# A change to a kernel

A Trainium2 kernel in raw Bass. Each change is traced through the code before it is run; then its result is given, and at the end why.

## The inputs

From the reference program:

~~~python
kernel_name = 'mk_gnn_preln_d2_gnn_r64_27f813'
~~~

The reference program's inputs, by name, type and shape:

~~~text
x: float32 [256, 1024]
src: int32 [8448]
dst: int32 [8448]
edge_weight: float32 [8448]
L0_gnn_W_hh: float32 [2048, 1024]
L0_gnn_b_hh: float32 [1024]
L0_gnn_W_oo: float32 [2048, 1024]
L0_gnn_b_oo: float32 [1024]
L0_gnn_W_ho: float32 [2048, 1024]
L0_gnn_b_ho: float32 [1024]
L0_gnn_W_a: float32 [1024, 1]
L0_gnn_b_a: float32 [1]
L0_gnn_W_hn: float32 [2048, 1024]
L0_gnn_b_hn: float32 [1024]
L0_gnn_W_on: float32 [2048, 1024]
L0_gnn_b_on: float32 [1024]
L1_gnn_bias: float32 [1024]
~~~

## The kernel

This version passes the check below. Parts that the changes do not touch are left out, as marked.

~~~python
import concourse.bass as bass
from concourse import mybir
from contextlib import ExitStack
P = 128
N = 256
NT = N // P
D = 1024
KC = D // P
HALF = 512
# ... lines 10 to 43 stand in the diff
    AX = mybir.AxisListType
    h_rows = nc.dram_tensor("h_rows", (N, D), f32, kind="Internal").ap()
    p_ho = nc.dram_tensor("p_ho", (N, D), f32, kind="Internal").ap()
    q_ho = nc.dram_tensor("q_ho", (N, D), f32, kind="Internal").ap()
    p_oo = nc.dram_tensor("p_oo", (N, D), f32, kind="Internal").ap()
    q_oo = nc.dram_tensor("q_oo", (N, D), f32, kind="Internal").ap()
    by_tile = lambda t: t.rearrange("(a p) d -> p a d", p=P)
    ctx = ExitStack()
    with ctx:
        sb = lambda name, shape, dt: ctx.enter_context(nc.sbuf_tensor(name, shape, dt))
        pb = lambda name, shape, dt: ctx.enter_context(nc.psum_tensor(name, shape, dt))
        sem = lambda name: ctx.enter_context(nc.semaphore(name))
        def shared(*makes):
# ... lines 57 to 72 stand in the diff
        wa = sb("wa", [P, D], f32)
        biases = sb("biases", [LOW0 + 32, D], f32r)
        selr = sb("selr", [LOW0 + 32, BIASES], f32r)
        ids = sb("ids", [P, ET, 2], i32)
# ... lines 77 to 90 stand in the diff
        mv = sb("mv", [P, NT, 2], f32)
        sd = sb("sd", [P, NT], f32)
        rs = sb("rs", [P, NT], f32)
# ... lines 94 to 130 stand in the diff
        s_idf = sem("ids_as_float")
        s_hst, s_hg = sem("h_stored"), [sem("hsrc_in"), sem("hdst_in")]
        s_tab = [sem("p_ho_stored"), sem("q_ho_stored"), sem("p_oo_stored"), sem("q_oo_stored")]
        s_gp = [sem(f"p_rows{i}") for i in range(NP)]
        s_gq = [sem(f"q_rows{i}") for i in range(NQ)]
        s_sum, s_used = sem("rows_added"), sem("rows_used")
        s_v = sem("vector_step")
        s_h, s_hT, s_hTc, s_hTl, s_hTf = sem("h_made"), sem("hT_made"), sem("hT_high"), sem("hT_low"), sem("hT_copied")
# ... lines 139 to 158 stand in the diff
        def _(sp):
            for t in range(NT):
                sp.dma_start(xs[:, t, :], by_tile(x)[:, t, :]).then_inc(s_x[t], 16)
            def load(q):
                sp.dma_start(W[:, q % WSLOTS, :], weights[q * P:(q + 1) * P, :]).then_inc(s_w[q % WSLOTS], 16)
            sp.dma_start(ids[:, :, :], edge_ids).then_inc(s_ids, 16)
# ... lines 165 to 181 left out
            sp.wait_ge(s_tab[2], 16)
            sp.dma_start(x1[:, :, :], by_tile(x)).then_inc(s_xlo, 16)
            for n, t in enumerate(TAIL):
                sp.wait_ge(s_ylo, n + 1)
                sp.dma_start(by_tile(out)[:, t, N:D], x1[:, t, N:D]).then_inc(s_out, 16)
            for n, t in enumerate(TAIL):
                sp.wait_ge(s_o, n + 1)
                sp.dma_start(by_tile(out)[:, t, 0:N], x1[:, t, 0:N]).then_inc(s_out, 16)
# ... lines 190 to 207 stand in the diff
                                    pattern=[[-1, P]], channel_multiplier=1)
            nc.gpsimd.affine_select(out=sel[:, :], in_=sel[:, :], compare_op=ALU.not_equal, fill=1.0, base=0,
                                    pattern=[[-1, BIASES]], channel_multiplier=1).then_inc(s_pool, 1)
            pool.wait_ge(s_pool, 4)
            nc.gpsimd.affine_select(out=sel[:, :], in_=sel[:, :], compare_op=ALU.not_equal, fill=1.0, base=-LOW0,
                                    pattern=[[-1, BIASES]], channel_multiplier=1).then_inc(s_const, 1)
            pool.wait_ge(s_ids, 16)
            nc.gpsimd.tensor_copy(idf[:, :, :], ids[:, :, :]).then_inc(s_idf, 1)
# ... lines 216 to 253 left out
        def _(act):
# ... lines 255 to 272 left out
            def evac(jobs, table):
                act.wait_ge(s_wused, jobs)
                for b in range(2 * NT):
                    nc.scalar.copy(T[:, table, b // 2, b % 2 * HALF:(b % 2 + 1) * HALF], psG[:, b, :]
                                   ).then_inc(s_evac, 1)
            def store(copied, table, dram, stored):
                act.wait_ge(s_evac, copied)
                act.dma_start(by_tile(dram), T[:, table, :, :]).then_inc(stored, 16)
# ... lines 281 to 300 left out
            for r in range(4):
                highs(KC + 4 + r, KC + 5 + r)
                act.wait_ge(s_hsT, r + 1)
                nc.scalar.copy(hsT[:, r // 2, 4 * (r % 2):4 * (r % 2) + 4, :],
# ... lines 305 to 359 stand in the diff
                nc.scalar.copy(AT[:, j, :], psB[:, j, 0:N]).then_inc(s_ATc, 1)
            for n, t in enumerate(TAIL):
                act.wait_ge(s_st2, n + 1)
                nc.scalar.activation(sd[:, t:t + 1], mv[:, t, 1:2], ACT.Sqrt, bias=epst[:, 0:1]).then_inc(s_sd2, 1)
                act.wait_ge(s_nb2, n + 1)
                nc.scalar.activation(h2[:, t, :], x1[:, t, 0:N], ACT.Relu, bias=nb[:, t:t + 1],
                                     scale=rs[:, t:t + 1]).then_inc(s_h2, 1)
# ... lines 367 to 370 left out
        def _(dve):
            steps = [0]
            def mark(ins):
                steps[0] += 1
                ins.then_inc(s_v, 1)
                return steps[0]
            def chain(ins):
                dve.wait_ge(s_v, mark(ins))
# ... lines 379 to 387 left out
            nc.vector.scalar_tensor_tensor(out=nb[:, :], in0=mv[:, :, 0], scalar=-1.0, in1=rs[:, :],
                                           op0=ALU.mult, op1=ALU.mult).then_inc(s_nb, 1)
            def low(q):
# ... lines 391 to 401 stand in the diff
                nc.vector.tensor_tensor(hTl[:, 2 * b:2 * b + 2, :], hT_banks[b].rearrange("p (k n) -> p k n", n=N),
                                        hTh[:, 2 * b:2 * b + 2, :].bitcast(f32), ALU.subtract).then_inc(s_hTl, 1)
            for q in range(4, KC):
                low(q)
            dve.wait_ge(s_bh, 2)
            low_rows = slice(LOW0, LOW0 + 32)
            nc.vector.tensor_tensor(biases[low_rows, :], brow[low_rows, :], biases[low_rows, :].bitcast(f32),
# ... lines 409 to 565 stand in the diff
                nc.vector.tensor_scalar(A[:, c, :], A[:, c, :], den[:, c:c + 1], None, ALU.mult).then_inc(s_alpha, 1)
            dve.wait_ge(s_lb, 16)
            dve.wait_ge(s_xlo, 16)
            for n, t in enumerate(TAIL):
                for half in range(2):
                    cols = slice(half * HALF, (half + 1) * HALF)
                    dve.wait_ge(s_up, 2 * n + half + 1)
# ... lines 573 to 578 left out
                nc.vector.scalar_tensor_tensor(out=nb[:, t:t + 1], in0=mv[:, t, 0:1], scalar=-1.0,
                                               in1=rs[:, t:t + 1], op0=ALU.mult, op1=ALU.mult).then_inc(s_nb2, 1)
            for n, t in enumerate(TAIL):
                nc.vector.tensor_tensor(x1[:, t, N:D], x1[:, t, N:D], brep[:, N:D], ALU.add).then_inc(s_ylo, 1)
                dve.wait_ge(s_h2, n + 1)
                chain(nc.vector.tensor_tensor(x1[:, t, 0:N], x1[:, t, 0:N], brep[:, 0:N], ALU.add))
            for n, t in enumerate(TAIL):
                dve.wait_ge(s_y, n + 1)
# ... lines 587 to 603 stand in the diff
                    if b == 0:
                        pe.wait_ge(s_h, t + 1)
                    for i in range(2):
                        k = 2 * b + i
                        last = nc.tensor.transpose(hT_banks[b][:, (2 * i + t) * P:(2 * i + t + 1) * P],
# ... lines 609 to 614 stand in the diff
            def split_chunk(q, k, opened, copied):
                pe.wait_ge(s_lo, q + 1)
# ... lines 617 to 627 left out
                ins.then_inc(s_wused, 1)
            def bias(row, rows, bank, copied):
                for half in range(2):
                    free(bank + half, copied)
                    nc.tensor.matmul(psG[rows, bank + half, :],
                                     selr[:, row:row + 1].broadcast_to((LOW0 + 32, rows.stop - rows.start)),
# ... lines 634 to 655 stand in the diff
                        pe.wait_ge(s_hg[r // 2], 16)
                    if r >= 2:
                        pe.wait_ge(s_hsTc, r - 1)
                    for q in range(4):
                        kk = 4 * (r % 2) + q
                        last = nc.tensor.transpose(psB[:, r % 2, q * P:(q + 1) * P],
                                                   hs[:, r // 2, kk * P:(kk + 1) * P], ident[:, :])
# ... lines 663 to 668 stand in the diff
                for k in range(KC):
                    q = SPLIT + c * KC + k
                    chunk_in(q)
                    for half in range(2):
                        last = nc.tensor.matmul(psG[:, half, :], hsT[:, c, k, :],
# ... lines 674 to 716 stand in the diff
                    q = SPLIT + HH + j
                    s = q % WSLOTS
                    chunk_in(q)
                    if u == 0 and k == 0:
                        pe.wait_ge(s_hh, 1)
                        pe.wait_ge(s_evac, 8)
                    if u == 1 and k == 0:
                        for t in range(NT):
                            bias(4, everyone, 2 * t, 8)
                    for t in range(NT):
                        for half in range(2):
                            if u > 1 and k == 0:
                                free(2 * t + half, 4 + 4 * u)
                            last = nc.tensor.matmul(psG[:, 2 * t + half, :], hT[:, k, t * P:(t + 1) * P],
                                                    W[:, s, half * HALF:(half + 1) * HALF],
                                                    start=u != 1 and k == 0, stop=k == KC - 1, skip_group_check=True)
                    last.then_inc(s_wused, 1)
                    return
                q = SPLIT + HH + PLAIN + 2 * k
                on, hn = q % WSLOTS, (q + 1) % WSLOTS
                if k == 0:
                    for t in range(NT):
                        bias(3, everyone, 2 * t, 20)
                    bias(2, slice(0, NH), 0, 20)
                chunk_in(q)
                for half in range(2):
                    nc.tensor.matmul(psG[:, 2 + half, :], hT[:, k, P:N], W[:, on, half * HALF:(half + 1) * HALF],
                                     start=False, stop=False, skip_group_check=True)
                chunk_in(q + 1)
                for half in range(2):
                    cols = slice(half * HALF, (half + 1) * HALF)
                    nc.tensor.matmul(psG[0:NH, half, :], hT[:, k, 0:NH], W[:, hn, cols],
                                     start=False, stop=False, skip_group_check=True)
# ... lines 750 to 788 stand in the diff
                    last = nc.tensor.transpose(psB[:, j, c * P:(c + 1) * P], A[:, c, j * P:(j + 1) * P], ident[:, :])
                last.then_inc(s_AT, 1)
# ... lines 791 to 812 left out
def kernel(**inputs):
# ... lines 814 to 817 left out
    D_ = 1024
    top = lambda w: a[f"L0_gnn_W_{w}"][:D_]
    bot = lambda w: a[f"L0_gnn_W_{w}"][D_:]
    cols = lambda v: v.reshape(-1, 128).T
    both = np.stack([top("on").reshape(-1, 128, D_), top("hn").reshape(-1, 128, D_)], axis=1).reshape(-1, D_)
# ... lines 823 to 829 stand in the diff
        "bias_rows": np.ascontiguousarray(np.stack([a[f"L0_gnn_b_{w}"] for w in ("ho", "hh", "hn", "on", "oo")])),
        "w_a": np.ascontiguousarray(a["L0_gnn_W_a"].reshape(1, -1)),
# ... lines 832 to 839 left out
~~~

## The check

Each version is built for the chip and then run in the instruction-level simulator with its race detector on. The run must end, and the outputs must be finite and agree with the reference within bounds. A version can fail by a data race, a semaphore race, a deadlock, NaN or inf, wrong values, a read of memory that it has not written, or a refusal by the build. The simulator fills memory that was never written with NaN and refuses most reads of bytes that still belong to an earlier tile. The race detector takes semaphore waits and drains, with what follows from them, as order. Queue order serves between TensorE's matmuls and transposes, except in the row-tile case below; on another engine it does not order a compute instruction's write after an earlier compute instruction's read, whatever the distance. It also counts as data races, when nothing orders them, two engines on one PSUM bank and 32-partition quadrant, reads included; two matmuls from different row tiles of one tiling mode into one bank and quadrant; and two Pool instructions in which different Q7 cores both read or both write the same 16 partitions, the cores being counted from each operand's start partition. A wait on an engine's compute instruction covers its earlier compute instructions. Most reads of SBUF or PSUM bytes last written under another tensor's name are refused, padding included.

## Change 1, to the kernel above

~~~diff
--- before.py
+++ after.py
@@ -10,34 +10,49 @@
 E = 8448
 ET = E // P
 NH = 64
-GT = 6
-GROUPS = ET // GT
 OO_TILES = 5
-MIXED = 8
-TILE0 = [1 + OO_TILES + GT * g for g in range(MIXED)] + [0] + [1 + OO_TILES + GT * g for g in range(MIXED, GROUPS - 1)]
-GATHERED = [t for g in range(GROUPS) for t in range(TILE0[g], TILE0[g] + GT) if t != 0]
+BEFORE_OO = 48
+HO = list(range(1 + OO_TILES, ET))
+OO = list(range(1, 1 + OO_TILES))
+LOT = 3
+HH_LOT = 2
+def lots():
+    end = len(HO) - LOT
+    parts = [HO[i:i + LOT] for i in range(0, BEFORE_OO, LOT)] + [OO[:LOT], OO[LOT:]]
+    parts += [HO[i:i + LOT] for i in range(BEFORE_OO, end, LOT)] + [HO[end:end + 2], HO[end + 2:]]
+    parts.insert(HH_LOT, [0])
+    return parts
+LOTS = lots()
+NLOTS = len(LOTS)
+EARLY = list(range(1 + OO_TILES))
+ENTRY = [len(EARLY) + sum(map(len, LOTS[:g])) for g in range(NLOTS + 1)]
+COUNTED = EARLY + [t for lot in LOTS for t in lot if t > OO_TILES]
+NTH = {t: i for i, t in enumerate(COUNTED)}
+LTH = {t: i for i, t in enumerate(t for lot in LOTS for t in lot)}
+LAST_OO = [OO[-1] in lot for lot in LOTS].index(True)
+GATHERED = [t for lot in LOTS for t in lot if t != 0]
 PLACE = {t: i for i, t in enumerate(GATHERED)}
 WSLOTS = 4
-NP = 11
-NQ = 12
-RING = 3
+NP = 12
+NQ = 8
+RING = 9
+WRING = 6
+LRING = 6
 SPLIT = 2 * KC
 HH = 2 * KC
 PLAIN = 4 * KC
 JOBS = 5 * KC
 CHUNKS = SPLIT + HH + PLAIN + 2 * KC
-PRE = 4
-STEP = 4
+JOBS_IN = [0] * (HH_LOT + 1) + [2] * (JOBS // 2) + [0] * (NLOTS - HH_LOT - 1 - JOBS // 2)
 BIASES = 5
 LOW0 = 32
 NEG = -3.0e38
 EPS = 1e-5
 TAIL = (1, 0)
-FAN_FIRST = 4
 def uses_before(q):
     gone = q - WSLOTS
     return gone + 1 if gone < SPLIT + HH + PLAIN else SPLIT + HH + PLAIN + (gone - SPLIT - HH - PLAIN) // 2 + 1
-def gnn_block(nc, x, edge_ids, dst_row, edge_w, weights, bias_rows, w_a, b_a, l1_bias, out):
+def gnn_block(nc, x, edge_ids, edge_w, weights, bias_rows, w_a, b_a, l1_bias, out):
     f32, f32r, bf16, i32 = mybir.dt.float32, mybir.dt.float32r, mybir.dt.bfloat16, mybir.dt.int32
     ALU = mybir.AluOpType
     ACT = mybir.ActivationFunctionType
@@ -57,16 +72,19 @@
             with ExitStack() as part:
                 return [part.enter_context(nc.sbuf_tensor(*m)) for m in makes]
         _, hsT = shared(("t_low", [P, 2, NT, D], f32), ("hsT", [P, 2, KC, P], f32))
+        _, inv_few = shared(("t_one", [P, NT, D], f32), ("inv_few", [P, 2, NT, N], f32))
         x1, AT, Wd, h2, h2T = shared(("x1", [P, NT, D], f32), ("AT", [P, NT, N], f32), ("Wd", [P, NT, N], f32),
                                      ("h2", [P, NT, N], f32), ("h2T", [P, NT, N], f32))
         T = sb("T", [P, 4, NT, D], f32)
-        brep, ohs_end, ohd_end = shared(("brep", [P, D], f32), ("ohs_end", [P, GT, N], bf16),
-                                        ("ohd_end", [P, GT, N], f32r))
+        brep, inv, off, Z, Ex = shared(("brep", [P, D], f32), ("inv", [P, NT, N], f32), ("off", [P, NT, N], f32),
+                                       ("Z", [P, NT, N], f32), ("Ex", [P, NT, N], f32))
         W = sb("W", [P, WSLOTS, D], f32)
         hT = sb("hT", [P, KC, N], f32)
         Wh, Wl, hTh, hTl = shared(("Wh", [P, WSLOTS, D], f32r), ("Wl", [P, WSLOTS, D], f32r),
                                   ("hTh", [P, KC, N], f32r), ("hTl", [P, KC, N], f32r))
         Gq = sb("Gq", [P, NQ, D], f32)
+        RW = sb("RW", [P, WRING, 2, N], f32r)
+        RL = sb("RL", [P, LRING, 2, N], f32r)
         xs, h = shared(("xs", [P, NT, D], f32), ("h", [P, NT, D], f32))
         _, hs = shared(("gp_low", [P, NP - 2, D], f32), ("hs", [P, 2, D], f32))
         Gp = sb("Gp", [P, NP, D], f32)
@@ -77,14 +95,9 @@
         idf = sb("idf", [P, ET, 2], f32)
         ewh = sb("ewh", [P, ET], f32r)
         ewl = sb("ewl", [P, ET], f32r)
-        dstb = sb("dstb", [P, E], bf16)
-        brow, ew, one = shared(("brow", [LOW0 + 32, D], f32), ("ew", [P, ET], f32), ("one", [1, P], bf16))
-        eqT = sb("eqT", [P, 2, NT, GT * P], bf16)
-        negm = sb("negm", [P, NT, GT * P], bf16)
         sel = sb("sel", [LOW0 + 32, BIASES], f32)
         ident = sb("ident", [P, P], f32)
         iota = sb("iota", [P, N], f32)
-        pid = sb("pid", [P, NT], f32)
         zero = sb("zero", [P, HALF], bf16)
         bar = sb("bar", [P, 1], f32)
         st = sb("st", [P, NT, 2, 6], f32)
@@ -94,37 +107,30 @@
         nb = sb("nb", [P, NT], f32)
         epst = sb("epst", [P, 1], f32)
         warm = sb("warm", [P, 1], f32)
-        lg = sb("lg", [P, 2, GT], f32)
-        lg0 = sb("lg0", [P, 1], f32)
+        lg = sb("lg", [P, 2, LOT], f32)
+        lgh = sb("lgh", [P, 2, LOT], f32r)
+        lgl = sb("lgl", [P, 2, LOT], f32r)
+        brow, ew = shared(("brow", [LOW0 + 32, D], f32), ("ew", [P, ET], f32))
+        few = sb("few", [P, 2, NT, N], f32)
+        L_few = sb("L_few", [P, 2, NT, N], f32)
         mx = sb("mx", [P, 2, NT], f32)
-        mres = sb("mres", [P, 2, NT], f32)
-        msp = sb("msp", [P, NT, 3], bf16)
-        mg = sb("mg", [P, GT], f32)
-        ed = sb("ed", [P, 2, GT + NT], f32)
-        ex = sb("ex", [P, 2, GT + NT], f32)
-        exh = sb("exh", [P, 2, GT], f32r)
-        exl = sb("exl", [P, 2, GT], f32r)
+        nm = sb("nm", [P, 2, NT], f32)
+        ed = sb("ed", [P, NT], f32)
+        fall = sb("fall", [P, NT], f32)
         ohd = sb("ohd", [P, RING, N], f32r)
-        ohs = sb("ohs", [P, RING, N], bf16)
-        R = sb("R", [P, RING, 4, N], f32r)
+        ohs = sb("ohs", [P, RING, N], f32r)
         A = sb("A", [P, NT, N], f32)
         den = sb("den", [P, NT], f32)
         psG = pb("psG", [P, 4, HALF], f32)
         psB = pb("psB", [P, 2, HALF], f32)
         psA = pb("psA", [P, NT, N], f32)
         psW = pb("psW", [P, NT, N], f32)
-        end_place = lambda i, part: R[:, i // 2, 2 * (i % 2) + part, :]
-        psM = psB[:, 0, GT // 2 * P:GT // 2 * P + 3 * GT]
-        rowsB = psB[:, :, 0:GT // 2 * P]
+        psC = psB[:, 0, :].rearrange("p (c n) -> p c n", n=N)
+        psF = psB[:, 1, :].rearrange("p (c n) -> p c n", n=N)
         whole = lambda ps: ps[:, :, :].rearrange("p c n -> p (c n)")
         hT_banks = [psB[:, 0, :], psB[:, 1, :], whole(psA), whole(psW)]
-        fan = [slice(c, min(c + HALF, E)) for c in range(0, E, HALF)]
-        def fan_bank(m):
-            bank = psG[:, m, :] if m < FAN_FIRST else whole(psA)
-            return bank[:, 0:fan[m].stop - fan[m].start]
-        s_one, s_fan, s_fanc = sem("ones_made"), sem("dst_fanned"), sem("dst_copied")
         s_x = [sem(f"x_in{t}") for t in range(NT)]
-        s_ids, s_ew, s_wa, s_small, s_dstb = map(sem, ("ids_in", "ew_in", "wa_in", "small_in", "dstb_in"))
+        s_ids, s_ew, s_wa, s_small = map(sem, ("ids_in", "ew_in", "wa_in", "small_in"))
         s_w = [sem(f"w_in{i}") for i in range(WSLOTS)]
         s_hi, s_lo, s_wused = sem("w_high_made"), sem("w_low_made"), sem("w_used")
         s_lb, s_const, s_eps, s_pool = sem("l1_bias_in"), sem("const_made"), sem("eps_made"), sem("pool_step")
@@ -139,20 +145,19 @@
         s_hsT, s_hsTc = sem("hsT_made"), sem("hsT_copied")
         s_evac = sem("unit_copied")
         s_ewh, s_bh, s_bl = sem("weights_high"), sem("biases_high"), sem("biases_low")
-        s_hh = sem("hh_logit")
-        s_lg, s_bc, s_m, s_mg = sem("logits_ready"), sem("logit_rows"), sem("max_ready"), sem("edge_max")
-        s_ed, s_ex, s_exs = sem("exp_in"), sem("exp_out"), sem("exp_split")
-        s_ohs, s_oh, s_prod, s_ohu = sem("src_onehot"), sem("dst_onehot"), sem("src_products"), sem("onehot_used")
-        s_oh_end, s_prod_end, s_end = sem("end_onehots"), sem("end_products"), sem("end_used")
-        s_acc, s_alpha = sem("group_added"), sem("A_over_den")
+        s_hh, s_split = sem("hh_logit"), sem("logits_split")
+        s_ohs, s_ohd = sem("src_onehot"), sem("dst_onehot")
+        s_wprod, s_lprod = sem("weight_products"), sem("logit_products")
+        s_counted, s_placed = sem("edges_counted"), sem("logits_placed")
+        s_few, s_Lfew = sem("few_counts_copied"), sem("few_logits_copied")
+        s_ef, s_exf = sem("few_exp_in"), sem("few_exp_out")
+        s_ed, s_ex, s_fall = sem("exp_in"), sem("exp_out"), sem("max_fall_out")
+        s_alpha = sem("A_over_den")
         s_xlo, s_ylo = sem("x_again"), sem("tail_columns_ready")
         s_AT, s_ATc, s_up = sem("AT_made"), sem("AT_copied"), sem("update_made")
         s_Wd, s_st2, s_sd2, s_nb2, s_h2 = sem("Wd_copied"), sem("var2"), sem("std2"), sem("norm2"), sem("h2_made")
         s_h2T, s_h2Tc, s_y, s_o, s_out = sem("h2T_made"), sem("h2T_copied"), sem("y_made"), sem("out_ready"), sem("out_stored")
         s_var, s_sd, s_nb = sem("var1"), sem("std1"), sem("norm1")
-        s_ind = sem("onehotT_ready")
-        RUN = GT * (GROUPS - 1)
-        LAST = GROUPS - 1
         ALL_JOBS = SPLIT + HH + JOBS
         block = ctx.enter_context(nc.Block())
         @block.sync
@@ -190,18 +195,12 @@
             sp.wait_ge(s_out, 16 * 2 * NT)
         @block.gpsimd
         def _(pool):
-            pool.dma_start(dstb[0:1, :], dst_row).then_inc(s_dstb, 16)
-            nc.gpsimd.memset(one[:, :], 1.0).then_inc(s_one, 1)
             nc.gpsimd.memset(epst[:, :], EPS).then_inc(s_eps, 1)
             nc.gpsimd.memset(ident[:, :], 0.0).then_inc(s_pool, 1)
             nc.gpsimd.memset(sel[:, :], 0.0).then_inc(s_pool, 1)
             nc.gpsimd.memset(brow[:, :], 0.0).then_inc(s_pool, 1)
             nc.gpsimd.memset(zero[:, :], 0.0)
-            nc.gpsimd.memset(A[:, :, :], 0.0)
-            nc.gpsimd.memset(mx[:, 1, :], NEG)
             nc.gpsimd.iota(iota[:, :], pattern=[[1, N]], base=0, channel_multiplier=0,
-                           allow_small_or_imprecise_dtypes=True)
-            nc.gpsimd.iota(pid[:, :], pattern=[[P, NT]], base=0, channel_multiplier=1,
                            allow_small_or_imprecise_dtypes=True)
             pool.wait_ge(s_pool, 3)
             nc.gpsimd.affine_select(out=ident[:, :], in_=ident[:, :], compare_op=ALU.not_equal, fill=1.0, base=0,
@@ -305,55 +304,64 @@
                                psB[:, r % 2, :].rearrange("p (k e) -> p k e", e=P)).then_inc(s_hsTc, 1)
             evac(2 * KC, 1)
             store(8, 1, q_ho, s_tab[1])
-            def product(n, tile, par, k, parts, source):
-                col = slice(tile, tile + 1)
-                factors = [exh[:, par, k:k + 1], exl[:, par, k:k + 1], ewh[:, col], ewl[:, col]]
-                for i in parts:
-                    last = nc.scalar.activation(R[:, n % RING, i, :], source, ACT.Copy, scale=factors[i].bitcast(f32))
-                last.then_inc(s_prod, 1)
-            def products(g, k0, k1):
-                for k in range(k0, k1):
-                    n = GT * g + k
-                    act.wait_ge(s_ohs, n + 1)
-                    if k == 0:
-                        act.wait_ge(s_exs, g + 1)
-                    product(n, TILE0[g] + k, g % 2, k, range(4), ohs[:, n % RING, :])
-            def exps(g):
-                act.wait_ge(s_ed, g + 1)
-                nc.scalar.activation(ex[:, g % 2, :], ed[:, g % 2, :], ACT.Exp).then_inc(s_ex, 1)
-            exps(0)
-            for g in range(LAST):
-                products(g, 0, 4)
-                if g + 1 < LAST:
-                    exps(g + 1)
-                products(g, 4, GT)
-                if g == 0:
-                    act.wait_ge(s_tab[0], 16)
-                    evac(SPLIT + HH + KC, 0)
-                    store(12, 0, p_oo, s_tab[2])
-                elif g == 2:
-                    act.wait_ge(s_tab[1], 16)
-                    evac(SPLIT + HH + 2 * KC, 1)
-                    store(16, 1, q_oo, s_tab[3])
-                elif g == 4:
-                    evac(SPLIT + HH + 3 * KC, 2)
-                elif g == 6:
-                    evac(SPLIT + HH + 4 * KC, 3)
-            for k in range(GT):
-                act.wait_ge(s_oh_end, k + 1)
-                act.wait_ge(s_ohu, RUN + k - RING + 1)
-                product(RUN + k, TILE0[LAST] + k, LAST % 2, k, (2, 3), ohs_end[:, k, :])
-            exps(LAST)
-            act.wait_ge(s_exs, GROUPS)
-            for k in range(GT):
-                act.wait_ge(s_ohu, RUN + GT)
-                for part, val in enumerate((exh, exl)):
-                    last = nc.scalar.activation(end_place(k, part), ohs_end[:, k, :], ACT.Copy,
-                                                scale=val[:, LAST % 2, k:k + 1].bitcast(f32))
-                last.then_inc(s_prod_end, 1)
+            def weight_products(first, tiles):
+                for i, t in enumerate(tiles):
+                    w = NTH[t]
+                    act.wait_ge(s_ohs, first + i + 1)
+                    if w >= WRING:
+                        act.wait_ge(s_counted, w - WRING + 1)
+                    for half, val in enumerate((ewh, ewl)):
+                        last = nc.scalar.activation(RW[:, w % WRING, half, :], ohs[:, (first + i) % RING, :].bitcast(f32),
+                                                    ACT.Copy, scale=val[:, t:t + 1].bitcast(f32))
+                    last.then_inc(s_wprod, 1)
+            def logit_products(g):
+                act.wait_ge(s_split, g + 1)
+                for i, t in enumerate(LOTS[g]):
+                    n = LTH[t]
+                    if n >= LRING:
+                        act.wait_ge(s_placed, n - LRING + 1)
+                    for half, val in enumerate((lgh, lgl)):
+                        last = nc.scalar.activation(RL[:, n % LRING, half, :],
+                                                    ohs[:, (ENTRY[g] + i) % RING, :].bitcast(f32), ACT.Copy,
+                                                    scale=val[:, g % 2, i:i + 1].bitcast(f32))
+                    last.then_inc(s_lprod, 1)
+            def lot_weights(g):
+                if LOTS[g][0] > OO_TILES:
+                    weight_products(ENTRY[g], LOTS[g])
+            weight_products(0, EARLY)
+            for kind, seen in enumerate((1, len(EARLY))):
+                act.wait_ge(s_counted, seen)
+                nc.scalar.copy(few[:, kind, :, :], psC).then_inc(s_few, 1)
+            lot_weights(0)
+            done = 0
+            for g in range(NLOTS):
+                if g + 1 < NLOTS:
+                    lot_weights(g + 1)
+                logit_products(g)
+                if g == HH_LOT or g == LAST_OO:
+                    act.wait_ge(s_placed, LTH[LOTS[g][-1]] + 1)
+                    nc.scalar.copy(L_few[:, g // LAST_OO, :, :], psF).then_inc(s_Lfew, 1)
+                done += JOBS_IN[g]
+                if g - LAST_OO == 2:
+                    act.wait_ge(s_ef, 1)
+                    for c in range(NT):
+                        nc.scalar.activation(L_few[:, :, c, :], L_few[:, :, c, :], ACT.Exp, bias=nm[:, 0, c:c + 1]
+                                             ).then_inc(s_exf, 1)
+                if JOBS_IN[g] and done % KC == 0 and done < JOBS:
+                    u = done // KC - 1
+                    if u < 2:
+                        act.wait_ge(s_tab[u], 16)
+                    evac(SPLIT + HH + done, u)
+                    if u < 2:
+                        store(12 + 4 * u, u, (p_oo, q_oo)[u], s_tab[2 + u])
+            act.wait_ge(s_tab[3], 16)
+            act.wait_ge(s_ed, 1)
+            for c in range(NT):
+                nc.scalar.activation(Ex[:, c, :], Z[:, c, :], ACT.Exp, bias=nm[:, 1, c:c + 1]).then_inc(s_ex, 1)
+            act.wait_ge(s_ed, 2)
+            nc.scalar.activation(fall[:, :], ed[:, :], ACT.Exp).then_inc(s_fall, 1)
             nc.scalar.activation(warm[:, :], epst[:, :], ACT.Sqrt)
-            act.wait_ge(s_tab[3], 16)
-            act.wait_ge(s_ohu, RUN + GT)
+            act.wait_ge(s_counted, ET)
             nc.scalar.copy(Wd[:, :, :], psW[:, :, :]).then_inc(s_Wd, 1)
             for j in range(NT):
                 act.wait_ge(s_AT, j + 1)
@@ -391,11 +399,6 @@
                 dve.wait_ge(s_hi, q + 1)
                 nc.vector.tensor_tensor(Wl[:, q % WSLOTS, :], W[:, q % WSLOTS, :], Wh[:, q % WSLOTS, :].bitcast(f32),
                                         ALU.subtract).then_inc(s_lo, 1)
-            def fan_copy(m):
-                dve.wait_ge(s_fan, m + 1)
-                nc.vector.tensor_copy(dstb[:, fan[m]], fan_bank(m)).then_inc(s_fanc, 1)
-            for m in range(FAN_FIRST):
-                fan_copy(m)
             for b in range(4):
                 low(b)
                 dve.wait_ge(s_hTc, b + 1)
@@ -409,157 +412,118 @@
                                     ALU.subtract).then_inc(s_bl, 1)
             for k in range(KC):
                 low(KC + k)
-                fan_copy(FAN_FIRST + k)
-            for m in range(FAN_FIRST + KC, len(fan)):
-                fan_copy(m)
             dve.wait_ge(s_ewh, 1)
             chain(nc.vector.tensor_tensor(ewl[:, :], ew[:, :], ewh[:, :].bitcast(f32), ALU.subtract))
-            dve.wait_ge(s_fanc, len(fan))
             dve.wait_ge(s_wa, 16)
             dve.wait_ge(s_small, 48)
             dve.wait_ge(s_const, 1)
             dve.wait_ge(s_idf, 1)
             def onehot(n, tile):
-                if n >= RING:
-                    dve.wait_ge(s_ohu, n + 1 - RING)
+                if RING <= n < RING + len(EARLY):
+                    dve.wait_ge(s_counted, n + 1 - RING)
+                elif n >= RING:
+                    dve.wait_ge(s_placed, n + 1 - RING - len(EARLY))
                 nc.vector.tensor_scalar(ohs[:, n % RING, :], iota[:, :], idf[:, tile, 0:1], None, ALU.is_equal
                                         ).then_inc(s_ohs, 1)
                 nc.vector.tensor_scalar(ohd[:, n % RING, :], iota[:, :], idf[:, tile, 1:2], None, ALU.is_equal
-                                        ).then_inc(s_oh, 1)
+                                        ).then_inc(s_ohd, 1)
             def total(i):
                 dve.wait_ge(s_gp[i % NP], 16 * (i // NP + 1))
                 dve.wait_ge(s_gq[i % NQ], 16 * (i // NQ + 1))
                 nc.vector.tensor_tensor(Gp[:, i % NP, :], Gp[:, i % NP, :], Gq[:, i % NQ, :], ALU.add).then_inc(s_sum, 1)
-            def logit(i, par, k):
+            def logit(i, col):
                 dve.wait_ge(s_sum, i + 1)
                 nc.vector.scalar_tensor_tensor(out=Gp[:, i % NP, :], in0=Gp[:, i % NP, :], scalar=0.0, in1=wa[:, :],
-                                               op0=ALU.max, op1=ALU.mult, accum_out=lg[:, par, k:k + 1]
-                                               ).then_inc(s_used, 1)
-            def sums(g, k0, k1):
-                for k in range(k0, k1):
-                    if TILE0[g] + k:
-                        total(PLACE[TILE0[g] + k])
-            def rows(g, k0, k1):
-                for k in range(k0, k1):
-                    if TILE0[g] + k:
-                        logit(PLACE[TILE0[g] + k], g % 2, k)
+                                               op0=ALU.max, op1=ALU.mult, accum_out=col).then_inc(s_used, 1)
+            def hh_logit(col):
+                dve.wait_ge(s_wused, SPLIT + HH)
+                both = psG[:, 0:2, :].rearrange("p b d -> p (b d)")
+                nc.vector.scalar_tensor_tensor(out=both, in0=both, scalar=0.0, in1=wa[:, :], op0=ALU.max, op1=ALU.mult,
+                                               accum_out=col).then_inc(s_hh, 1)
+            def lot_onehots(g, k0, k1):
+                if g < NLOTS:
+                    for k in range(k0, min(k1, len(LOTS[g]))):
+                        onehot(ENTRY[g] + k, LOTS[g][k])
+            def lot_start(g):
+                if g < NLOTS and LOTS[g][0]:
+                    total(PLACE[LOTS[g][0]])
+            def lot_logits(g):
+                for k, t in enumerate(LOTS[g]):
+                    if t and k:
+                        total(PLACE[t])
+                    lot_onehots(g + 1, k, k + 1 if k + 1 < len(LOTS[g]) else LOT)
+                    col = lg[:, g % 2, k:k + 1]
+                    if t:
+                        logit(PLACE[t], col)
                     else:
-                        chain(nc.vector.tensor_copy(lg[:, g % 2, k:k + 1], lg0[:, :]))
-            def logits(g):
-                dve.wait_ge(s_used, PLACE[TILE0[g] + GT - 1] + 1)
-                nc.vector.tensor_scalar(lg[:, g % 2, :], lg[:, g % 2, :], bar[:, 0:1], None, ALU.add).then_inc(s_lg, 1)
-            def running_max(g):
-                par = g % 2
-                dsts = dstb[:, TILE0[g] * P:(TILE0[g] + GT) * P]
+                        hh_logit(col)
+            def lot_split(g):
+                size = len(LOTS[g])
+                if LOTS[g][0]:
+                    dve.wait_ge(s_used, PLACE[LOTS[g][-1]] + 1)
+                else:
+                    dve.wait_ge(s_hh, 1)
+                if g >= 2:
+                    dve.wait_ge(s_lprod, LTH[LOTS[g - 2][-1]] + 1)
+                chain(nc.vector.tensor_scalar(lgh[:, g % 2, 0:size], lg[:, g % 2, 0:size], bar[:, 0:1], None, ALU.add))
+                nc.vector.scalar_tensor_tensor(out=lgl[:, g % 2, 0:size], in0=lg[:, g % 2, 0:size], scalar=bar[:, 0:1],
+                                               in1=lgh[:, g % 2, 0:size].bitcast(f32), op0=ALU.add, op1=ALU.subtract
+                                               ).then_inc(s_split, 1)
+            def few_max():
+                dve.wait_ge(s_tab[3], 16)
+                dve.wait_ge(s_few, 2)
+                chain(nc.vector.tensor_scalar(inv_few[:, :, :, :], few[:, :, :, :], 1.0, None, ALU.max))
+                chain(nc.vector.reciprocal(inv_few[:, :, :, :], inv_few[:, :, :, :]))
+                dve.wait_ge(s_Lfew, 2)
+                chain(nc.vector.tensor_tensor(L_few[:, :, :, :], L_few[:, :, :, :], inv_few[:, :, :, :], ALU.mult))
+                chain(nc.vector.tensor_scalar(inv_few[:, :, :, :], few[:, :, :, :], 0.5, NEG, ALU.is_lt, ALU.mult))
+                chain(nc.vector.tensor_tensor(L_few[:, :, :, :], L_few[:, :, :, :], inv_few[:, :, :, :], ALU.add))
                 for c in range(NT):
-                    nc.vector.tensor_scalar(eqT[:, par, c, :], dsts, pid[:, c:c + 1], None, ALU.is_equal
-                                            ).then_inc(s_ind, 1)
-                    masked = mark(nc.vector.tensor_scalar(negm[:, c, :], dsts, pid[:, c:c + 1], NEG, ALU.not_equal,
-                                                          ALU.mult))
-                dve.wait_ge(s_v, masked)
-                dve.wait_ge(s_bc, g + 1)
-                for c in range(NT):
-                    largest = mark(nc.vector.tensor_tensor_reduce(
-                        out=negm[:, c, :].rearrange("p (a e) -> p a e", a=2), in0=rowsB,
-                        in1=negm[:, c, :].rearrange("p (a e) -> p a e", a=2), scale=1.0,
-                        scalar=mx[:, 1 - par, c:c + 1], op0=ALU.add, op1=ALU.max, accum_out=mx[:, par, c:c + 1]))
-                dve.wait_ge(s_v, largest)
-                nc.vector.tensor_tensor(ed[:, par, GT:GT + NT], mx[:, 1 - par, :], mx[:, par, :], ALU.subtract)
-                chain(nc.vector.tensor_copy(msp[:, :, 0], mx[:, par, :]))
-                chain(nc.vector.tensor_tensor(mres[:, 0, :], mx[:, par, :], msp[:, :, 0], ALU.subtract))
-                chain(nc.vector.tensor_copy(msp[:, :, 1], mres[:, 0, :]))
-                chain(nc.vector.tensor_tensor(mres[:, 1, :], mres[:, 0, :], msp[:, :, 1], ALU.subtract))
-                nc.vector.tensor_copy(msp[:, :, 2], mres[:, 1, :]).then_inc(s_m, 1)
-            def below_max(g):
-                dve.wait_ge(s_mg, g + 1)
-                chain(nc.vector.tensor_reduce(mg[:, :], psM.rearrange("p (t s) -> p t s", s=3), AX.X, ALU.add))
-                nc.vector.tensor_tensor(ed[:, g % 2, 0:GT], lg[:, g % 2, :], mg[:, :], ALU.subtract).then_inc(s_ed, 1)
-            def split_exp(g):
-                dve.wait_ge(s_ex, g + 1)
-                chain(nc.vector.tensor_copy(exh[:, g % 2, :], ex[:, g % 2, 0:GT]))
-                nc.vector.tensor_tensor(exl[:, g % 2, :], ex[:, g % 2, 0:GT], exh[:, g % 2, :].bitcast(f32), ALU.subtract
-                                        ).then_inc(s_exs, 1)
-            def add(g, whole_row=False):
-                if g < LAST:
-                    dve.wait_ge(s_ohu, GT * (g + 1))
-                else:
-                    dve.wait_ge(s_end, GT)
-                if g:
-                    dve.wait_ge(s_acc, g)
-                for c in range(NT):
-                    last = nc.vector.scalar_tensor_tensor(out=A[:, c, :], in0=A[:, c, :],
-                                                          scalar=ex[:, g % 2, GT + c:GT + c + 1], in1=psA[:, c, :],
-                                                          op0=ALU.mult, op1=ALU.add,
-                                                          **({"accum_out": den[:, c:c + 1]} if whole_row else {}))
-                last.then_inc(s_acc, 1)
-            sums(0, 0, 1)
-            for k in range(1, GT):
-                sums(0, k, k + 1)
-                rows(0, k - 1, k)
-            rows(0, GT - 1, GT)
-            logits(0)
-            sums(1, 0, 1)
-            running_max(0)
-            rows(1, 0, 1)
-            dve.wait_ge(s_wused, SPLIT + HH)
-            nc.vector.scalar_tensor_tensor(out=psG[:, 0:2, :].rearrange("p b d -> p (b d)"),
-                                           in0=psG[:, 0:2, :].rearrange("p b d -> p (b d)"), scalar=0.0,
-                                           in1=wa[:, :], op0=ALU.max, op1=ALU.mult, accum_out=lg0[:, 0:1]
-                                           ).then_inc(s_hh, 1)
-            sums(1, 1, 2)
-            below_max(0)
-            rows(1, 1, 2)
-            sums(1, 2, 3)
-            split_exp(0)
-            rows(1, 2, 3)
-            for k in range(3, GT):
-                sums(1, k, k + 1)
-                rows(1, k, k + 1)
-            logits(1)
-            for g in range(LAST - 1):
-                tile0, far = TILE0[g], g + 2
-                sums(far, 0, 1)
-                if g:
-                    add(g - 1)
-                onehot(GT * g, tile0)
-                rows(far, 0, 1)
-                running_max(g + 1)
-                onehot(GT * g + 1, tile0 + 1)
-                onehot(GT * g + 2, tile0 + 2)
-                sums(far, 1, 2)
-                onehot(GT * g + 3, tile0 + 3)
-                rows(far, 1, 2)
-                sums(far, 2, 3)
-                below_max(g + 1)
-                rows(far, 2, 3)
-                sums(far, 3, 4)
-                onehot(GT * g + 4, tile0 + 4)
-                rows(far, 3, 4)
-                sums(far, 4, 5)
-                onehot(GT * g + 5, tile0 + 5)
-                split_exp(g + 1)
-                rows(far, 4, 5)
-                sums(far, 5, 6)
-                rows(far, 5, 6)
-                logits(far)
-            g = LAST - 1
-            add(g - 1)
-            for k in range(RING):
-                onehot(GT * g + k, TILE0[g] + k)
+                    last = mark(nc.vector.tensor_reduce(mx[:, 0, c:c + 1], L_few[:, :, c, :], AX.XY, ALU.max))
+                dve.wait_ge(s_v, last)
+                nc.vector.tensor_scalar(nm[:, 0, :], mx[:, 0, :], -1.0, None, ALU.mult).then_inc(s_ef, 1)
+            def few_sums():
+                dve.wait_ge(s_exf, NT)
+                chain(nc.vector.tensor_tensor(L_few[:, :, :, :], L_few[:, :, :, :], few[:, :, :, :], ALU.mult))
+                chain(nc.vector.tensor_tensor(A[:, :, :], L_few[:, 0, :, :], L_few[:, 1, :, :], ALU.add))
+            for n, t in enumerate(EARLY):
+                onehot(n, t)
+            lot_onehots(0, 0, LOT)
+            lot_start(0)
+            for g in range(NLOTS):
+                lot_logits(g)
+                lot_start(g + 1)
+                lot_split(g)
+                if g - LAST_OO == 2:
+                    few_max()
+                elif g - LAST_OO == 3:
+                    few_sums()
             dve.wait_ge(s_wused, ALL_JOBS)
-            for k in range(GT):
-                tile = TILE0[LAST] + k
-                nc.vector.tensor_scalar(ohs_end[:, k, :], iota[:, :], idf[:, tile, 0:1], None, ALU.is_equal)
-                nc.vector.tensor_scalar(ohd_end[:, k, :], iota[:, :], idf[:, tile, 1:2], None, ALU.is_equal
-                                        ).then_inc(s_oh_end, 1)
-            running_max(LAST)
-            for k in range(RING, GT):
-                onehot(GT * g + k, TILE0[g] + k)
-            below_max(LAST)
-            split_exp(LAST)
-            add(g)
-            add(LAST, whole_row=True)
-            dve.wait_ge(s_acc, GROUPS)
+            dve.wait_ge(s_counted, ET)
+            chain(nc.vector.tensor_scalar(inv[:, :, :], psC, 1.0, None, ALU.max))
+            chain(nc.vector.reciprocal(inv[:, :, :], inv[:, :, :]))
+            chain(nc.vector.tensor_scalar(off[:, :, :], psC, 0.5, NEG, ALU.is_lt, ALU.mult))
+            dve.wait_ge(s_placed, ET)
+            for c in range(NT):
+                scaled = mark(nc.vector.tensor_tensor(Z[:, c, :], psA[:, c, :], inv[:, c, :], ALU.mult))
+            for c in range(NT):
+                dve.wait_ge(s_v, scaled - NT + 1 + c)
+                largest = mark(nc.vector.tensor_tensor_reduce(out=Z[:, c, :], in0=Z[:, c, :], in1=off[:, c, :], scale=1.0,
+                                                              scalar=mx[:, 0, c:c + 1], op0=ALU.add, op1=ALU.max,
+                                                              accum_out=mx[:, 1, c:c + 1]))
+            dve.wait_ge(s_v, largest)
+            nc.vector.tensor_scalar(nm[:, 1, :], mx[:, 1, :], -1.0, None, ALU.mult).then_inc(s_ed, 1)
+            nc.vector.tensor_tensor(ed[:, :], mx[:, 0, :], mx[:, 1, :], ALU.subtract).then_inc(s_ed, 1)
+            for c in range(NT):
+                dve.wait_ge(s_ex, c + 1)
+                scaled = mark(nc.vector.tensor_tensor(Ex[:, c, :], Ex[:, c, :], psC[:, c, :], ALU.mult))
+            dve.wait_ge(s_fall, 1)
+            for c in range(NT):
+                dve.wait_ge(s_v, scaled - NT + 1 + c)
+                summed = mark(nc.vector.scalar_tensor_tensor(out=A[:, c, :], in0=A[:, c, :], scalar=fall[:, c:c + 1],
+                                                             in1=Ex[:, c, :], op0=ALU.mult, op1=ALU.add,
+                                                             accum_out=den[:, c:c + 1]))
+            dve.wait_ge(s_v, summed)
             chain(nc.vector.tensor_scalar(den[:, :], den[:, :], 0.5, None, ALU.max))
             chain(nc.vector.reciprocal(den[:, :], den[:, :]))
             for c in range(NT):
@@ -587,17 +551,6 @@
                 nc.vector.tensor_tensor(x1[:, t, 0:N], x1[:, t, 0:N], (psW, psA)[t][:, 0, :], ALU.add).then_inc(s_o, 1)
         @block.tensor
         def _(pe):
-            def fan_out(m):
-                if m == FAN_FIRST:
-                    pe.wait_ge(s_hTl, 3)
-                    pe.wait_ge(s_hTf, 3)
-                elif m > FAN_FIRST:
-                    pe.wait_ge(s_fanc, m)
-                nc.tensor.matmul(fan_bank(m), one[:, :], dstb[0:1, fan[m]], start=True, stop=True).then_inc(s_fan, 1)
-            pe.wait_ge(s_one, 1)
-            pe.wait_ge(s_dstb, 16)
-            for m in range(FAN_FIRST):
-                fan_out(m)
             pe.wait_ge(s_const, 1)
             for b in range(4):
                 for t in range(NT):
@@ -609,6 +562,8 @@
                                                    h[:, t, k * P:(k + 1) * P], ident[:, :])
                     if t == NT - 1:
                         last.then_inc(s_hT, 1)
+            def clear(bank):
+                nc.tensor.matmul(bank, zero[:, 0:P], zero[:, :], start=True, stop=False, skip_group_check=True)
             def free(bank, copied):
                 if copied is not None:
                     pe.wait_ge(s_evac, copied + bank + 1)
@@ -634,22 +589,20 @@
                                      biases[:, half * HALF:(half + 1) * HALF], start=True, stop=False,
                                      skip_group_check=True)
             everyone = slice(0, P)
-            pe.wait_ge(s_fanc, FAN_FIRST)
             for k in range(KC):
                 if k % 2 == 0:
                     pe.wait_ge(s_hTl, k // 2 + 1)
                 split_chunk(k, k, False, None)
                 if k == 4:
                     pe.wait_ge(s_hTf, 4)
-                    nc.tensor.matmul(whole(psW), zero[:, 0:P], zero[:, :], start=True, stop=False,
-                                     skip_group_check=True)
+                    clear(whole(psW))
+                    clear(whole(psA))
             pe.wait_ge(s_bl, 1)
             pe.wait_ge(s_bh, 2)
             bias(0, everyone, 0, 0)
             bias(0, everyone, 2, 0)
             for k in range(KC):
                 split_chunk(KC + k, k, True, None)
-                fan_out(FAN_FIRST + k)
                 r = k
                 if r < 4:
                     if r % 2 == 0:
@@ -663,6 +616,41 @@
                     last.then_inc(s_hsT, 1)
             def chunk_in(q):
                 pe.wait_ge(s_w[q % WSLOTS], 16 * (q // WSLOTS + 1))
+            def place(maps, bank, slot):
+                for c in range(NT):
+                    for m in maps:
+                        ins = nc.tensor.matmul(bank[:, c, :], ohd[:, slot, c * P:(c + 1) * P], m,
+                                               start=False, stop=False, skip_group_check=True)
+                return ins
+            def count(first, tiles):
+                for i, t in enumerate(tiles):
+                    slot, w = (first + i) % RING, NTH[t]
+                    pe.wait_ge(s_ohs, first + i + 1)
+                    pe.wait_ge(s_ohd, first + i + 1)
+                    if t == 1:
+                        pe.wait_ge(s_few, 1)
+                    elif t == HO[0]:
+                        pe.wait_ge(s_few, 2)
+                    if t <= 1 or t == HO[0]:
+                        clear(psB[:, 0, :])
+                    place([ohs[:, slot, :]], psC, slot)
+                    pe.wait_ge(s_wprod, w + 1)
+                    place([RW[:, w % WRING, half, :] for half in range(2)], psW, slot).then_inc(s_counted, 1)
+            def lot_count(g):
+                if g < NLOTS and LOTS[g][0] > OO_TILES:
+                    count(ENTRY[g], LOTS[g])
+            def lot_place(g):
+                for i, t in enumerate(LOTS[g]):
+                    n = LTH[t]
+                    if t == 0:
+                        clear(psB[:, 1, :])
+                    elif t == 1:
+                        pe.wait_ge(s_Lfew, 1)
+                        clear(psB[:, 1, :])
+                    bank = psF if t <= OO_TILES else psA
+                    pe.wait_ge(s_lprod, n + 1)
+                    place([RL[:, n % LRING, half, :] for half in range(2)], bank, (ENTRY[g] + i) % RING
+                          ).then_inc(s_placed, 1)
             pe.wait_ge(s_hsTc, 4)
             bias(1, everyone, 0, 4)
             for c in range(2):
@@ -674,43 +662,8 @@
                                                 W[:, q % WSLOTS, half * HALF:(half + 1) * HALF],
                                                 start=False, stop=c == 1 and k == KC - 1, skip_group_check=True)
                     last.then_inc(s_wused, 1)
-                    m = FAN_FIRST + KC + c * KC + k
-                    if m < len(fan):
-                        fan_out(m)
-            def spread(g):
-                pe.wait_ge(s_lg, g + 1)
-                for k in range(GT):
-                    a, q = divmod(k, GT // 2)
-                    last = nc.tensor.matmul(psB[:, a, q * P:(q + 1) * P],
-                                            lg[:, g % 2, k:k + 1].broadcast_to((P, P)), ident[:, :],
-                                            start=True, stop=True)
-                last.then_inc(s_bc, 1)
-            def edge_max(g):
-                pe.wait_ge(s_ind, (g + 1) * 2)
-                pe.wait_ge(s_m, g + 1)
-                for k in range(GT):
-                    for c in range(NT):
-                        last = nc.tensor.matmul(psM[:, 3 * k:3 * k + 3], eqT[:, g % 2, c, k * P:(k + 1) * P],
-                                                msp[:, c, :], start=c == 0, stop=c == NT - 1)
-                last.then_inc(s_mg, 1)
-            def clear(g):
-                if g:
-                    pe.wait_ge(s_acc, g)
-                else:
-                    pe.wait_ge(s_fanc, len(fan))
-                nc.tensor.matmul(whole(psA), zero[:, 0:P], zero[:, :], start=True, stop=False, skip_group_check=True)
-            def place(n, parts, dst):
-                pe.wait_ge(s_prod, n + 1)
-                for c in range(NT):
-                    for q in parts:
-                        ins = nc.tensor.matmul((psA if q < 2 else psW)[:, c, :], dst[:, c * P:(c + 1) * P],
-                                               R[:, n % RING, q, :], start=False, stop=False, skip_group_check=True)
-                ins.then_inc(s_ohu, 1)
-            def places(g, k0, k1):
-                for k in range(k0, k1):
-                    n = GT * g + k
-                    pe.wait_ge(s_oh, n + 1)
-                    place(n, range(4), ohd[:, n % RING, :])
+                    if k % 2 and c * KC + k >= 5:
+                        count((c * KC + k - 5) // 2, EARLY[(c * KC + k - 5) // 2:(c * KC + k - 5) // 2 + 1])
             def job(j):
                 u, k = divmod(j, KC)
                 if u < 4:
@@ -750,39 +703,14 @@
                     last = nc.tensor.matmul(psG[NH:P, half, :], hT[:, k, NH:P], W[:, on, cols],
                                             start=False, stop=False, skip_group_check=True)
                 last.then_inc(s_wused, 1)
-            spread(0)
-            for j in range(PRE):
-                job(j)
-                if j == 0:
-                    edge_max(0)
-            spread(1)
+            lot_count(0)
             pe.wait_ge(s_hTf, 4)
-            for g in range(LAST - 1):
-                jobs = iter(range(PRE + STEP * g, PRE + STEP * (g + 1)))
-                job(next(jobs))
-                clear(g)
-                places(g, 0, 3)
-                edge_max(g + 1)
-                job(next(jobs))
-                places(g, 3, GT)
-                job(next(jobs))
-                spread(g + 2)
-                job(next(jobs))
-            g = LAST - 1
-            clear(g)
-            places(g, 0, RING)
-            edge_max(LAST)
-            places(g, RING, GT)
-            for k in range(GT):
-                place(RUN + k, (2, 3), ohd_end[:, k, :])
-            clear(LAST)
-            for k in range(GT):
-                pe.wait_ge(s_prod_end, k + 1)
-                for c in range(NT):
-                    for part in range(2):
-                        ins = nc.tensor.matmul(psA[:, c, :], ohd_end[:, k, c * P:(c + 1) * P], end_place(k, part),
-                                               start=False, stop=False, skip_group_check=True)
-                ins.then_inc(s_end, 1)
+            jobs = iter(range(JOBS))
+            for g in range(NLOTS):
+                for _ in range(JOBS_IN[g]):
+                    job(next(jobs))
+                lot_count(g + 1)
+                lot_place(g)
             for j in range(NT):
                 for c in range(NT):
                     pe.wait_ge(s_alpha, c + 1)
@@ -823,7 +751,6 @@
     arrays = {
         "x": a["x"],
         "edge_ids": np.ascontiguousarray(np.stack([cols(a["src"]), cols(a["dst"])], axis=2)),
-        "dst_row": np.ascontiguousarray(a["dst"].reshape(1, -1)),
         "edge_w": np.ascontiguousarray(cols(a["edge_weight"])),
         "weights": np.ascontiguousarray(np.concatenate(
             [top("ho"), bot("ho"), top("hh"), bot("hh"), top("oo"), bot("oo"), bot("hn"), bot("on"), both])),
~~~

### Trace

1. The hunks, in order.
 - Constants: groups of 6 become 24 lots; NP 11→12, NQ 12→8, RING 3→9; WRING = LRING = 6; `dst_row` goes.
 - SBUF: `inv_few` over T table 1; `inv/off/Z/Ex` over W; `RW`, `RL` added after Gq; `few`, `L_few` over `brow`, `ew`; `ohs` becomes f32r.
 - PSUM: `psC` = psB bank 0, `psF` = psB bank 1. Semaphores replaced.
 - Pool: the dst load, the memsets of `one`, `A` and `mx`, and the iota of `pid`, removed.
 - ACT: weight and logit products, copies of few counts, exps.
 - DVE: running max replaced by count and mean-logit matrices.
 - PE: fan-out removed, `clear(psA)` moved early, `count`/`place` added.
 - Host: `dst_row` removed.

2. Lots. HO = 6..65 (60 tiles). Lots 0,1 are HO; lot 2 = [0]; 3..16 HO; 17 = [1,2,3]; 18 = [4,5]; 19..21 HO; 22 = [63,64]; 23 = [65]. Sizes 6+1+42+3+2+9+2+1 = 66. LAST_OO = 18. JOBS_IN = 3 zeros, 20 twos, 1 zero: 24 entries, 40 jobs. COUNTED = 6+60 = 66, so `s_counted` and `s_placed` both reach ET.

3. Space in KiB: T 32, W 16, hT 8, Gq 32, RW 12, RL 12, Gp 48, wa 4, biases 4, few and L_few 8, ohd and ohs 18, A 2: 196. The small tensors add about 5, giving about 201 of 208, over 5 KiB clear.

4. Overlays. Wh, Wl (32 KiB) lie under Gq; hTh, hTl (16) under RW and the first 4 KiB of RL. Can ACT write RW while PE still reads hTh? `weight_products(0, EARLY)` stands after `evac(2 * KC, 1)`, which waits `s_wused` 16, the end of the split chunks. Closed. xs and h lie under Gp 0..3, and hs under Gp 10..11, following NP. The gather waits are in omitted lines; the gathered tables can only exist after `s_wused` 16.

5. `few` covers brow and `L_few` starts on ew. Brow is read for biases high and low before DVE reaches the one-hots; ACT writes `few` only after `s_counted` 1, which needs `s_ohs` 1. The reads of ew precede `s_ohs` too. Each kind is fully written before `few_max`, which waits `s_few` 2 and `s_Lfew` 2.

6. `inv_few` lies on table 1, later AT and Wd. `few_max` waits `s_tab[3]`, the q_oo store. Wd is written after `s_ed`, later in DVE's stream than every `inv_few` access. x1 is table 0, disjoint. inv/off sit in W slot 1, Z/Ex in slot 2; DVE waits `s_wused` ALL_JOBS = 72 first. ACT's Ex follows `s_ed`.

7. PSUM bits. At k == 4 PE has waited `s_hTl` 3 and `s_hTf` 4, then clears psW and psA. psA is hT bank 2, covered by count 3. The psW clear stood there before; what hTf covers is in omitted lines. The removed `s_fanc` waits guarded only the fan-out writes. Later `place` calls use start=False with bits set by the clear; the Trainium skill's PSUM page gives accumulation there.

8. psC. Early counts fall at c*8+k = 5,7,9,11,13,15, indices 0..5. Tile 0 clears bank 0 after `s_hsTc` 4. Tile 1 waits `s_few` 1, tile 6 waits `s_few` 2; ACT copies at `s_counted` 1 and 6. No bank overlap. psF: tile 0 clears bank 1, ACT copies at `s_placed` 7, and tile 1 waits `s_Lfew` 1. The second copy is at g=18, index 18//18 = 1. Does ACT's copy meet PE in bank 1 after that? Nothing writes psF after tile 5 until the AT transposes, behind `s_alpha`.

9. One-hot ring. n=9..14 reuse early slots and wait `s_counted` 1..6. n=15 reuses n=6 (LTH 0) and waits `s_placed` 1. In general n-9 has LTH n-15, and the wait is n-14. PE order puts a lot's count before its place, and ACT's reads precede through `s_wprod` and `s_lprod`. Exact.

10. Can the rings deadlock? Onehots of lot g+1 are made in lot g, and `lot_place(h)` needs `lot_count(h+1)`, so h ≤ g-1 is needed. Lot 3 (g=2): tile index 0, lot 0. Lot 5 (g=4): index 6, lot 2, needing count of lot 3, made. Lot 21 (g=20): 51..53, lots 17 and 18. Lot 23 (g=22): 56, lot 19. All hold. ACT issues weights(g+1) before logits(g); LRING needs LTH six back, always an earlier lot, whose next count has its weights. WRING needs tiles six back in COUNTED, already countable.

11. Jobs. `done` is 8,16,24,32 at g = 6,10,14,18, so evacs u=0..3; the next unit starts one lot later and needs `s_evac` 12,16,20,24, which those evacs give (8+4 each). Job 0 waits `s_hh`, made at DVE g=2, while jobs start at g=3. hh_logit waits `s_wused` 32 with no PE job blocking it.

12. DVE same-engine order. Is lg[g%2] rewritten while `lot_split(g-2)` may still read it? The chain wait in `lot_split(g-1)` is on a later DVE instruction, and a wait covers earlier ones. lgh/lgl reuse waits `s_lprod` of lot g-2. Totals run in PLACE order: lot 2 is skipped by `LOTS[g][0]`, and lot 3 starts at PLACE 6.

13. few_max at g=20 and few_sums at g=21: ACT at g=20 waits `s_ef`, DVE at g=21 waits `s_exf` 2. ACT's earlier waits in g=20 need only onehots of lot 21 and split 20, both before few_max. No cycle.

14. Final DVE part. Z, off, mx[:,0] and mx[:,1] are each waited via `s_v`; `scaled - NT + 1 + c` names the c-th product. A is fully written by few_sums, so the removed memset is not missed; mx[:,0] is likewise written by the reduce.

15. Values. Equal (src,dst) in one category share a logit, so sum/count is that logit. Empty cells: 0·1 + NEG. With no few edge, nm = 3e38 and exp(0)=1 is multiplied by count 0. mx0-mx1 ≤ 0, so fall stays finite; both NEG gives 1·0. den is clamped at 0.5. High/low f32r parts keep logits near fp32. psA holds HO only, psC is recleared at tile 6, psW takes all tiles.

16. Operand rules: ohd and ohs are both written as f32r by DVE, RW and RL as f32r by ACT; matmul outputs are 256 fp32 in one bank. The tensor ops have at most one PSUM input. The 4-D `few` patterns are contiguous. Pool's three `s_pool` memsets remain; `zero` and `iota` are before `s_const`. ewl is chained before `s_ohs`.

17. Weighing. No fault was found. The riskiest access is the one-hot ring rewrite shared by ACT and PE, closed by `dve.wait_ge(s_placed, n + 1 - RING - len(EARLY))`. What remains is the omitted Pool gather code and builder legality. A pass is expected.

Verdict before the run: it passes the check (chance of passing: 80 in 100).

### Result

The version passed the check. It also gave the right result on a Trainium2 chip.

## Why change 1 passed

A near version failed with a data race:

~~~text
RaceCondition: Single-core race (core 0)
WRITE(brow) without proper synchronization with prior op READ(epst) which is Activation instruction #1, but this WRITE is only synchronized with Activation instructions through #0.
Prior Instruction I-767 : ACT Activation wait:S[eps_made]>=1 out=[dt.float32@warm_set:[[1, 128], [1, 1]]] in=[dt.float32@epst_set:[[1, 128], [1, 1]], 0, 1, 0] func=ActivationFunctionType.Sqrt 
Current Instruction I-235 :  PL Memset out=[dt.float32@brow_set:[[1024, 64], [1, 1024]]] mode=Const constant=0  update:S[pool_step]++1
~~~

From that version to this one:

~~~diff
--- before.py
+++ after.py
@@ -96,5 +96,4 @@
         ewh = sb("ewh", [P, ET], f32r)
         ewl = sb("ewl", [P, ET], f32r)
-        brow, ew = shared(("brow", [LOW0 + 32, D], f32), ("ew", [P, ET], f32))
         sel = sb("sel", [LOW0 + 32, BIASES], f32)
         ident = sb("ident", [P, P], f32)
@@ -112,4 +111,5 @@
         lgh = sb("lgh", [P, 2, LOT], f32r)
         lgl = sb("lgl", [P, 2, LOT], f32r)
+        brow, ew = shared(("brow", [LOW0 + 32, D], f32), ("ew", [P, ET], f32))
         few = sb("few", [P, 2, NT, N], f32)
         L_few = sb("L_few", [P, 2, NT, N], f32)
~~~

The change removes `eqT` (6144 bytes per partition), which used to follow the shared `brow`, `ew`, `one` (4096 + 264 + 256 = 4616 bytes). The code decides the case: `shared` enters its tensors in `with ExitStack() as part:` and releases them on return, so the next allocations take the same bytes. What stands after the `shared` line is therefore what must be idle while `brow` and `ew` live.

In this version `few` (4096 bytes) follows and matches `brow`, and `L_few` takes the bytes of `ew`. Both are first written late. ACT writes `few` only after `act.wait_ge(s_counted, seen)`. That count needs `s_ohs` and `s_ohd` increments which DVE issues after its reads of `brow` and `ew`.

The near version keeps the line before `sel`. There `sel`, `ident`, `iota`, `zero`, `bar`, `st`, `mv`, `sd`, `rs` and `nb` come to 2720 bytes before `epst`, padding aside, so `epst` lies inside `brow`. The message names that pair: Pool's `Memset` of `brow` against ACT's `Sqrt` into `warm`, which reads `epst`. ACT waits for `eps_made`, but nothing makes Pool wait for ACT's read. Pool's write is therefore not ordered after that read, as the message says. Other overlaps with `ident`, `iota` and `zero` are likely faults too, not run.

The trace in hindsight. The forecast was right. Step 5 decided it: it has `few` over `brow` and `L_few` over `ew` and orders their first writes after the old reads, though it does not compare sizes or ask what else could lie there.

Step 4, "can only exist after `s_wused` 16", holds for `q_ho`. For `p_ho` the count is 8, since `bias(0, everyone, 0, 0)` follows the first eight chunks and waits for copies of unit 0.

Step 13, "need only onehots of lot 21 and split 20", omits the `s_counted` and `s_placed` waits. Lot 20 needs `s_placed` 52 to 54, from lots 17 and 18, so no cycle follows.

Steps 4 and 7 rested partly on left-out lines. The pass settles the doubts about gathers and builder legality for this run.

To carry over. When a change removes or reorders buffers near a helper that releases its tensors on return, list what is allocated next, add its bytes against the released ones, and check that each first write waits for the old tensor's last read and that no early constant lands there.
